# A change to a kernel

A Trainium2 kernel in raw Bass. Each change is traced through the code before it is run; then its result is given, and at the end why.

## The inputs

From the reference program:

~~~python
kernel_name = 'mk_vit_tower_cls_d2_tok_img1024_r4_761f64'
~~~

The reference program's inputs, by name, type and shape:

~~~text
x: float32 [16, 3, 96, 96]
cls_tok: float32 [1, 1, 256]
L0_tok_Wp: float32 [768, 256]
L0_tok_bp: float32 [256]
L0_tok_ln1_g: float32 [768]
L0_tok_ln1_b: float32 [768]
L0_tok_ln2_g: float32 [256]
L0_tok_ln2_b: float32 [256]
L0_attn_Wq: float32 [256, 256]
L0_attn_bq: float32 [256]
L0_attn_Wk: float32 [256, 256]
L0_attn_bk: float32 [256]
L0_attn_Wv: float32 [256, 256]
L0_attn_bv: float32 [256]
L0_attn_Wo: float32 [256, 256]
L0_attn_bo: float32 [256]
L0_ffn_centroids: float32 [8, 256]
L0_ffn_ln_g: float32 [8, 256]
L0_ffn_ln_b: float32 [8, 256]
L0_ffn_w1: float32 [8, 1024, 256]
L0_ffn_b1: float32 [8, 1024]
L0_ffn_w2: float32 [8, 256, 1024]
L0_ffn_b2: float32 [8, 256]
L1_attn_w_q: float32 [256, 256]
L1_attn_w_k: float32 [256, 256]
L1_attn_w_v: float32 [256, 256]
L1_attn_w_o: float32 [256, 256]
L1_ffn_router_w: float32 [256, 8]
L1_ffn_router_b: float32 [8]
L1_ffn_w1: float32 [8, 256, 2048]
L1_ffn_w2: float32 [8, 1024, 256]
~~~

## The kernel

This version passes the check below. Parts that the changes do not touch are left out, as marked.

~~~python
from contextlib import ExitStack
import numpy as np
import concourse.bass as bass
from concourse import mybir
P = 128
IMAGES, CHANNELS, SIDE, PATCH = 16, 3, 96, 16
GRID = SIDE // PATCH
SEQ = GRID * GRID + 1
TOKENS = IMAGES * SEQ
TILES = -(-TOKENS // P)
ROWS = TILES * P
D = 256
DC = D // P
# ... lines 14 to 16 left out
PAIRS = IMAGES // 2
PW = 2 * SEQ
# ... lines 19 to 22 left out
WIN = P
# ... lines 24 to 27 left out
EPS = 1e-5
SCALE = HD ** -0.5
NEG = -1e30
HALF_EVEN = 12582912.0
# ... lines 32 to 36 left out
AX = mybir.AxisListType
def constant_columns():
    p = np.arange(P)[:, None]
    token = np.arange(ROWS).reshape(TILES, P).T
    inv_freq = 1.0 / 10000.0 ** (np.arange(0, HD, 2, dtype=np.float32) / HD)
    angle = np.outer(np.arange(SEQ, dtype=np.float32), inv_freq.astype(np.float32))
# ... lines 43 to 45 left out
    causal = np.where(np.arange(SEQ)[None, :] > q[:, None], NEG, 0.0)
    valid = (token < TOKENS)
    image = np.where(valid, token // SEQ, -1)
    is_patch = valid & (token % SEQ != 0)
    flat = np.arange(ROWS)
    tables = {
        "ident": np.eye(P),
# ... lines 53 to 57 left out
        "head2": ((p // SEQ) == (np.arange(D)[None, :] // HD) % 2),
        "of_image": (image[:, :, None] == np.arange(IMAGES)).reshape(P, -1),
# ... lines 60 to 64 left out
        "first": np.broadcast_to(EXPERTS - np.arange(EXPERTS), (P, EXPERTS)),
# ... lines 66 to 70 left out
    row_tables = {
        "image_of": (flat // SEQ)[None, :] == np.arange(IMAGES)[:, None],
        "patch_row": np.pad(np.stack([(flat % SEQ == 0), (flat % SEQ != 0)]), ((0, IMAGES - 2), (0, 0))),
    }
    where, at = {}, 0
    for name, table in tables.items():
        where[name] = (at, at + table.shape[1])
        at += table.shape[1]
# ... lines 79 to 82 left out
def vit_tower(nc, xp, cls_ln2b, Wp, ln1, bp, ln2_g, const, const_rows, wa0, ba0, wo0, bo0, cent, w1_0, w2_0, par_0, b2_0,
              wa1, router, router_b, w1_1, w2_1, out):
    with ExitStack() as ctx:
        def sb(name, shape, dt=F32):
            return ctx.enter_context(nc.sbuf_tensor(name, shape, dt))
        def sem(name):
            return ctx.enter_context(nc.semaphore(name))
# ... lines 90 to 92 left out
        def table(name, rows=P):
            a, b = CONST_AT[name]
            return cst[0:rows, a:b]
        cst_rows = sb("cst_rows", CONST_ROWS.shape)
        image_of, patch_row = cst_rows[:, 0:ROWS], cst_rows[0:2, ROWS:2 * ROWS]
        ident = table("ident")
        identb = sb("identb", [P, P], BF16)
        causal_b = sb("causal_b", [P, 8 * SEQ], BF16)
        patches = sb("patches", [P, TILES, PD])
        wide = sb("wide", [P, IMAGES * D])
        patchT = wide[:, 0:PC * ROWS].rearrange("p (c n) -> p c n", n=ROWS)
# ... lines 104 to 121 left out
        xd, z = xd_z[:, 0], xd_z[:, 1]
        vT = xd_z[:].rearrange("p a t d -> p (a t d)")[:, 0:DC * IMAGES * 2 * SEQ].rearrange(
            "p (c i o k) -> p c i o k", c=DC, i=IMAGES, o=2)
        xT = sb("xT", [P, DC, ROWS])
        oT = sb("oT", [P, DC, ROWS])
        xqb = sb("xqb", [P, TILES, D], BF16)
        xTb = sb("xTb", [P, DC, ROWS], BF16)
        mv3 = sb("mv3", [P, 3, TILES, 2])
        veps3 = sb("veps3", [P, 3, TILES])
        rstd3 = sb("rstd3", [P, 3, TILES])
        stats = sb("stats", [P, TILES, 3, 6])
        mv = sb("mv", [P, TILES, 2])
        veps = sb("veps", [P, TILES])
        rstd = sb("rstd", [P, TILES])
        stat2 = sb("stat2", [P, TILES, 3])
# ... lines 137 to 142 stand in the diff
        invT = sb("invT", [P, ROWS])
        wsum = sb("wsum", [P, 4])
        wmean = sb("wmean", [P, 4])
        wscale = sb("wscale", [P, 4])
        qk_scale = sb("qk_scale", [P, 1])
        qr, kr = (patches[:].rearrange("p t d -> p (t d)")[:, i * DC * ROWS:(i + 1) * DC * ROWS].rearrange("p (c n) -> p c n", n=ROWS)
                  for i in range(2))
        qW = sb("qW", [P, 2, DC, 2, QPAD])
        kM = sb("kM", [P, 2, DC, 2, 4, SEQ])
        vM = sb("vM", [PW, 2, 2, D])
        sc = sb("sc", [P, 2, 2, 8 * SEQ])
        prob = sb("prob", [P, 2, HEADS, SEQ])
# ... lines 155 to 184 left out
        hid = patches[:].rearrange("p t d -> p (t d)")[:, 2 * DC * ROWS:2 * DC * ROWS + FC * WIN].rearrange("p (f n) -> p f n", n=WIN)
        act_a = sb("act_a", [P, 2, WIN])
        zw = sb("zw", [P, 2, D])
        psum = ctx.enter_context(nc.psum_tensor("psum", [P, 8, 512], F32))
        block = None
        S = {}
        def s(name):
            if name not in S:
                S[name] = sem(name)
            return S[name]
        class Chain:
# ... lines 196 to 201 left out
            def post(self, ins):
                ins.then_inc(self.sem, 1)
                self.n += 1
                return self.n
            def until(self, ticket):
                self.eng.wait_ge(self.sem, ticket)
# ... lines 208 to 216 left out
        def loads(sp):
# ... lines 218 to 224 left out
            for dst, src in ((bp_s, bp), (ln2g_s, ln2_g)):
                sp.dma_start(dst[:], src.rearrange("(a d) -> a d", a=1).to_broadcast([P, D])).then_inc(s("in_rows"), 16)
# ... lines 227 to 232 left out
            sp.dma_start(bo0_s[:], bo0.rearrange("(a d) -> a d", a=1).to_broadcast([P, D])).then_inc(s("in_attn0"), 16)
# ... lines 234 to 236 left out
            sp.dma_start(routerb_s[:], router_b.rearrange("(a d) -> a d", a=1).to_broadcast([P, EXPERTS])).then_inc(s("in_moe1"), 16)
            sp.wait_ge(s("zeros"), 1)
            for slots in (slots_in, slots_out):
                sp.dma_start(slots[:, :].rearrange("(w p) d -> p w d", p=P),
                             zero[:].rearrange("p (o d) -> p o d", o=1).to_broadcast([P, SLOTS // P, D])).then_inc(s("slots_zeroed"), 16)
        ZEROED = 32
        def norm_vector(dve, do, src, dst, tag, eps_done, prepare=None):
            made, counted = {}, {}
            for i in range(TILES + 2):
                if i < TILES and prepare is not None:
                    made[i] = do.post(prepare(i))
                if 1 <= i <= TILES:
                    if prepare is not None:
                        do.until(made[i - 1])
                    counted[i - 1] = do.post(nc.vector.bn_stats(stats[:, i - 1, 0, :], src[:, i - 1, :]))
                if i >= 2:
                    do.until(counted[i - 2])
                    last = do.post(nc.vector.bn_aggr(mv[:, i - 2, :], stats[:, i - 2, 0:1, :]))
            do.until(last)
            nc.vector.tensor_scalar(veps[:], mv[:, :, 1], EPS, None, ALU.add).then_inc(s("veps_ready"), 1)
            dve.wait_ge(s("rstd_ready"), eps_done)
            for i in range(TILES):
                nc.vector.tensor_scalar(dst[:, i, :], src[:, i, :], mv[:, i, 0:1], rstd[:, i:i + 1],
                                        ALU.subtract, ALU.mult).then_inc(s(tag), 1)
        EMBED_STAGES = ([("patch", 0), ("patch", 1), ("patch_norm", 0), ("patch", 2), ("patch_norm", 1), ("patch", 3),
                         ("patch_norm", 2), ("patch", 4), ("patch_norm", 3), ("patch_norm", 4)]
                        + [("y", 0), ("h", 0), ("y", 1), ("x", 0), ("h", 1), ("y", 2), ("x", 1), ("h", 2), ("y", 3), ("x", 2),
                           ("h", 3), ("y", 4), ("x", 3), ("h", 4), ("x", 4)])
        POWERS_OF = {"patch": 0, "y": 1, "h": 2}
        NORMS = 3 * TILES
        EMBED_POWERS = [stage for stage in EMBED_STAGES if stage[0] in POWERS_OF]
# ... lines 268 to 273 stand in the diff
            def rstd_of(kind, i):
                return rstd3[:, POWERS_OF[kind], i:i + 1]
            def statistics(kind, i, src, groups=1):
                width = src.shape[-1] // groups
                for g in range(groups):
                    counted = do.post(nc.vector.bn_stats(stats[:, i, g, :], src[:, g * width:(g + 1) * width]))
                do.until(counted)
                do(nc.vector.bn_aggr(mv3[:, POWERS_OF[kind], i, :], stats[:, i, 0:groups, :]))
                nc.vector.tensor_scalar(veps3[:, POWERS_OF[kind], i:i + 1], mv3[:, POWERS_OF[kind], i, 1:2], EPS, None,
                                        ALU.add).then_inc(s("veps_ready"), 1)
            def power_done(kind, i):
                dve.wait_ge(s("rstd_ready"), EMBED_POWERS.index((kind, i)) + 1)
            for stage, i in EMBED_STAGES:
# ... lines 287 to 289 left out
                elif stage == "patch_norm":
                    power_done("patch", i)
                    nc.vector.tensor_scalar(patches[:, i, :], patches[:, i, :], mean_of("patch", i), rstd_of("patch", i),
                                            ALU.subtract, ALU.mult).then_inc(s("patch_normed"), 1)
                elif stage == "y":
                    if i == 0:
                        dve.wait_ge(s("in_rows"), 48)
                        dve.wait_ge(s("bias_ps"), 1)
                        nc.vector.tensor_tensor(bp_s[:], psum[:, 7, 0:D], bp_s[:], ALU.add).then_inc(s("bias_row"), 1)
                        dve.wait_ge(s("bias_row"), 1)
                    dve.wait_ge(s("y_ps"), i + 1)
                    nc.vector.tensor_tensor(x[:, i, :], psum[:, 4 + i % 2, 0:D], bp_s[:], ALU.add).then_inc(s("y_read"), 1)
                    dve.wait_ge(s("y_read"), i + 1)
                    statistics("y", i, x[:, i, :])
                elif stage == "h":
# ... lines 305 to 307 left out
                    do(nc.vector.tensor_tensor(rstd_of("y", i), rstd_of("y", i), table("is_patch")[:, i:i + 1], ALU.mult))
                    do(nc.vector.scalar_tensor_tensor(out=xd[:, i, :], in0=x[:, i, :], scalar=mean_of("y", i), in1=ln2g_s[:],
                                                      op0=ALU.subtract, op1=ALU.mult))
                    dve.wait_ge(s("cls_ps"), i + 1)
                    nc.vector.scalar_tensor_tensor(out=h[:, i, :], in0=xd[:, i, :], scalar=rstd_of("y", i), in1=psum[:, 6 + i % 2, 0:D],
                                                   op0=ALU.mult, op1=ALU.add).then_inc(s("h_made"), 1)
                    dve.wait_ge(s("h_made"), i + 1)
                    statistics("h", i, h[:, i, :])
                else:
                    power_done("h", i)
                    nc.vector.tensor_scalar(x[:, i, :], h[:, i, :], mean_of("h", i), rstd_of("h", i),
                                            ALU.subtract, ALU.mult).then_inc(s("x_attn0"), 1)
            dve.wait_ge(s("in_attn0"), 64)
            dve.wait_ge(s("x_attn0"), TILES)
            for i in range(TILES):
                last = do.post(nc.vector.tensor_tensor(h[:, i, :], h[:, i, :], bo0_s[:], ALU.add))
            do.until(last)
        def embed_gpsimd(pool):
            pool.wait_ge(s("in_first"), 16)
            for n, (kind, i) in enumerate(EMBED_POWERS):
                k = POWERS_OF[kind]
                pool.wait_ge(s("veps_ready"), n + 1)
                nc.gpsimd.tensor_tensor(rstd3[:, k, i:i + 1], veps3[:, k, i:i + 1], table("minus_half")[:, 0:1],
                                        ALU.pow).then_inc(s("rstd_ready"), 1)
        def two_banks(c):
            b = 2 * (c % 2)
            return psum[:, b:b + 2, :].rearrange("p b n -> p (b n)")[:, 0:ROWS]
        def patch_banks(i):
            b = 2 * (i % 2)
            return psum[:, b:b + 2, :].rearrange("p b n -> p (b n)")[:, 0:PD]
        def tile_bank(i):
            return psum[:, i, 0:D]
        def embed_scalar(act, do):
            act.wait_ge(s("in_embed"), 32)
            for c in range(PC):
                nc.scalar.activation(wpg_s[:, c, :], wp_s[:, c, :], ACT.Copy, scale=ln1_s[:, 0, c:c + 1]).then_inc(s("wpg_ready"), 1)
            act.wait_ge(s("in_first"), 16)
            nc.scalar.activation(identb[:], ident, ACT.Copy)
            for i in range(TILES):
                if i == 1:
                    for c in range(PC):
                        nc.scalar.activation(ln1b_s[:, c, :], ident, ACT.Identity, scale=0.0,
                                             bias=ln1_s[:, 1, c:c + 1]).then_inc(s("ln1b_ready"), 1)
                act.wait_ge(s("patchT_ps"), i + 1)
                nc.scalar.activation(patchT[:, :, i * P:(i + 1) * P], patch_banks(i).rearrange("p (c n) -> p c n", n=P),
                                     ACT.Copy).then_inc(s("patchT"), 1)
            act.wait_ge(s("in_const"), 32)
            nc.scalar.activation(causal_b[:], table("causal"), ACT.Copy).then_inc(s("identb_ready"), 1)
        def embed_tensor(pe):
            def turn(i):
# ... lines 358 to 360 left out
                for c in range(PC):
                    last = nc.tensor.transpose(patch_banks(i)[:, c * P:(c + 1) * P], patches[:, i, c * P:(c + 1) * P], ident)
                last.then_inc(s("patchT_ps"), 1)
            def embed(i):
# ... lines 365 to 369 left out
                for c in range(PC):
                    last = nc.tensor.matmul(psum[:, 4 + i % 2, 0:D], patchT[:, c, i * P:(i + 1) * P], wpg_s[:, c, :],
                                            start=(c == 0), stop=(c == PC - 1))
                last.then_inc(s("y_ps"), 1)
            def row_constants(i):
                if i >= 2:
                    pe.wait_ge(s("h_made"), i - 1)
                nc.tensor.matmul(psum[:, 6 + i % 2, 0:D], patch_row[:, i * P:(i + 1) * P], cls_s[:],
# ... lines 378 to 383 left out
            for c in range(PC):
                last = nc.tensor.matmul(psum[:, 7, 0:D], ln1b_s[:, c, :], wp_s[:, c, :], start=(c == 0), stop=(c == PC - 1))
# ... lines 386 to 400 left out
        def turn_tensor(pe, src, ready, tag):
            for i in range(TILES):
                pe.wait_ge(s(ready), i + 1)
                for c in range(DC):
                    last = nc.tensor.transpose(psum[:, i, c * P:(c + 1) * P], src[:, i, c * P:(c + 1) * P], ident)
                last.then_inc(s(tag + "_ps"), 1)
        def turn_scalar(act, dst, tag):
            for i in range(TILES):
                act.wait_ge(s(tag + "_ps"), i + 1)
                nc.scalar.activation(dst[:, :, i * P:(i + 1) * P], psum[:, i, 0:DC * P].rearrange("p (c n) -> p c n", n=P),
                                     ACT.Copy).then_inc(s(tag), 1)
        def bank(b, parts=P):
            return psum[0:parts, b, :]
# ... lines 414 to 416 left out
        def attention(layer):
            done = layer * PAIRS
            L = f"_a{layer}"
            src = xT if layer == 0 else xTb
# ... lines 421 to 456 left out
            def project_vector(dve):
                count = 0
                for n, unit in enumerate(units):
                    if unit[0] == "v" and layer == 1:
                        _, g, c, half = unit
                        dve.wait_ge(s("unit" + L), n + 1)
                        nc.vector.tensor_tensor(values_twice(c, half), twice(unit_psum(n)[:, 0:HALF]),
                                                twice(invT[:, half * HALF:(half + 1) * HALF]), ALU.mult).then_inc(s("v_read" + L), 1)
# ... lines 465 to 468 left out
                    if layer == 0:
# ... lines 470 to 472 left out
                        nc.vector.scalar_tensor_tensor(
                            out=images(sc[:, turn % 2, part, :]), in0=images(unit_psum(n)[:, 0:HALF]), scalar=ba0_s[:, g, c:c + 1],
                            in1=table("sin" if part else "cos").rearrange("p (o k) -> p o k", o=1).to_broadcast([P, IMAGES // 2, SEQ]),
                            op0=ALU.add, op1=ALU.mult).then_inc(s("qk_read" + L), 1)
                    else:
                        dst = qr if g == Q else kr
                        nc.vector.tensor_tensor(dst[:, c, half * HALF:(half + 1) * HALF], unit_psum(n)[:, 0:HALF],
                                                invT[:, half * HALF:(half + 1) * HALF], ALU.mult).then_inc(s("qk_read" + L), 1)
                    count += 1
            def project_gpsimd(pool):
                if layer == 0:
                    turn = 0
                    for unit in units:
                        if unit[0] == "qk" and unit[1] in (Q, K):
# ... lines 487 to 489 left out
                            nc.gpsimd.tensor_tensor(dst[:, c, half * HALF:(half + 1) * HALF], sc[:, turn % 2, 0, :],
                                                    sc[:, turn % 2, 1, :], ALU.add).then_inc(s("rotated"), 1)
# ... lines 492 to 498 left out
            def project_scalar(act):
                for n, unit in enumerate(units):
                    if unit[0] == "v" and layer == 0:
                        _, g, c, half = unit
                        act.wait_ge(s("unit" + L), n + 1)
                        nc.scalar.activation(values_twice(c, half), twice(unit_psum(n)[:, 0:HALF]), ACT.Identity,
                                             bias=ba0_s[:, 4, c:c + 1]).then_inc(s("v_read" + L), 1)
                    if unit[0] == "t":
                        p = unit[1]
                        act.wait_ge(s("unit" + L), n + 1)
                        nc.scalar.activation(vD[:, 2 * p:2 * p + 2, :], unit_psum(n, PW).rearrange("p (j d) -> p j d", d=D),
                                             ACT.Copy).then_inc(s("t_read" + L), 1)
# ... lines 511 to 555 left out
            def tensor(pe):
                pe.wait_ge(s("identb_ready"), 1)
# ... lines 558 to 587 left out
            def softmax_vector(dve, p, buf):
                heads = lambda a: a.rearrange("p r (n k) -> p r n k", k=SEQ)
                dve.wait_ge(s("sc_ps"), done + p + 1)
                nc.vector.reduce_max(smax[:, buf], heads(scores_psum(buf)), AX.X).then_inc(s("smax"), 1)
# ... lines 592 to 594 left out
                nc.vector.tensor_tensor(heads(sc[:, buf]), heads(scores_psum(buf)),
                                        smax[:, buf].rearrange("p r (n o) -> p r n o", o=1).to_broadcast([P, 2, 8, SEQ]),
                                        ALU.subtract).then_inc(s("sc_read"), 1)
# ... lines 598 to 603 left out
            def output_vector(dve, p, buf):
                dve.wait_ge(s("o_ps"), done + p + 1)
                nc.vector.reciprocal(srec[:], bank(6 + buf)[:, DC * PW:2 * DC * PW]).then_inc(s("srec"), 1)
# ... lines 607 to 653 left out
            def scalar(act):
                def step(p, buf):
# ... lines 656 to 663 left out
                    nc.scalar.activation(pT[:, buf], psum[0:PW, 4:6, :].rearrange("p b (g n) -> p (b g) n", n=P),
                                         ACT.Copy).then_inc(s("pT_ready"), 1)
# ... lines 666 to 674 left out
        def moe(layer):
# ... lines 676 to 686 left out
            def windows(engine, body, before=None):
                engine.wait_ge(s("table" + L), 1)
# ... lines 689 to 699 left out
            def logits_tensor(pe):
# ... lines 701 to 708 left out
                nc.tensor.matmul(bank(5)[:, 0:EXPERTS], table("earlier"), mine[:], start=True, stop=True)
                nc.tensor.matmul(bank(6)[:, 0:EXPERTS], table("ones"), mine[:], start=True, stop=True).then_inc(s("ranks" + L), 1)
            def route_vector(dve, do):
                T8 = [P, TILES, EXPERTS]
                per_expert = lambda a: a.rearrange("p (o e) -> p o e", o=1).to_broadcast(T8)
                per_row = lambda a: a.rearrange("p (t o) -> p t o", o=1).to_broadcast(T8)
                dve.wait_ge(s("logits" + L), 1)
                logits = bank(7)[:, 0:TILES * EXPERTS].rearrange("p (t e) -> p t e", e=EXPERTS)
                if layer == 0:
                    do(nc.vector.reduce_max(lmax[:], logits, AX.X))
                    ranked, top = logits, lmax
                    nc.vector.tensor_copy(gate[:], lmax[:]).then_inc(s("gate_in" + L), 1)
                else:
                    do(nc.vector.tensor_tensor(lg[:], logits, per_expert(routerb_s[:]), ALU.add))
                    do(nc.vector.reduce_max(lmax[:], lg[:], AX.X))
                    nc.vector.tensor_tensor(lexp[:], lg[:], per_row(lmax[:]), ALU.subtract).then_inc(s("gate_in" + L), 1)
                    dve.wait_ge(s("gate_exp" + L), 1)
                    do(nc.vector.reduce_max(lmax[:], lexp[:], AX.X))
                    ranked, top = lexp[:], lmax
                do(nc.vector.tensor_tensor(r1[:], ranked, per_row(top[:]), ALU.is_equal))
                do(nc.vector.tensor_tensor(r1[:], r1[:], per_expert(table("first")), ALU.mult))
                do(nc.vector.reduce_max(rsmall[:], r1[:], AX.X))
                do(nc.vector.tensor_tensor(hot[:], r1[:], per_row(rsmall[:]), ALU.is_equal))
                do(nc.vector.tensor_tensor(hot[:], hot[:], per_row(table("valid")), ALU.mult))
                nc.vector.reduce_sum(mine[:], hot[:].rearrange("p t e -> p e t"), AX.X).then_inc(s("hot" + L), 1)
                ct = cmp[:].rearrange("p (t e u) -> p t e u", e=EXPERTS, u=TILES)
                for i in range(TILES):
                    last = do.post(nc.vector.tensor_tensor(
                        ct[:, i], hot[:].rearrange("p u e -> p e u"),
                        table("tiles_before")[:, i * TILES:(i + 1) * TILES].rearrange("p (o u) -> p o u", o=1).to_broadcast([P, EXPERTS, TILES]),
                        ALU.mult))
                do.until(last)
                last = do.post(nc.vector.reduce_sum(rank[:], ct, AX.X))
                if layer == 0:
                    do(nc.vector.tensor_tensor(tokstat[:, :, 0], rstd[:], rstd[:], ALU.mult))
                    do(nc.vector.tensor_tensor(tokstat[:, :, 1], tokstat[:, :, 0], mv[:, :, 1], ALU.mult))
                    nc.vector.tensor_scalar(veps[:], tokstat[:, :, 1], EPS, None, ALU.add).then_inc(s("veps_ready"), 1)
                dve.wait_ge(s("ranks" + L), 1)
                do.until(last)
                c5 = cmp[:, 0:EXPERTS * TILES].rearrange("p (e t) -> p e t", t=TILES)
                do(nc.vector.tensor_tensor(c5, bank(6)[:, 0:EXPERTS].rearrange("p (e o) -> p e o", o=1).to_broadcast([P, EXPERTS, TILES]),
                                           table("full").rearrange("p (o t) -> p o t", o=1).to_broadcast([P, EXPERTS, TILES]), ALU.is_gt))
                ranked_in = do.post(nc.vector.tensor_tensor(rank[:], rank[:], per_expert(bank(5)[:, 0:EXPERTS]), ALU.add))
                do(nc.vector.reduce_sum(nwin[:], c5, AX.X))
                c8 = cmp[:, EXPERTS * TILES:EXPERTS * (TILES + EXPERTS)].rearrange("p (e f) -> p e f", f=EXPERTS)
                do(nc.vector.tensor_tensor(c8, table("upto").rearrange("p (e f) -> p e f", f=EXPERTS),
                                           nwin[:].rearrange("p (o f) -> p o f", o=1).to_broadcast([P, EXPERTS, EXPERTS]), ALU.mult))
                do(nc.vector.reduce_sum(wend[:], c8, AX.X))
                do(nc.vector.tensor_tensor(wbeg[:], wend[:], nwin[:], ALU.subtract))
                do.until(ranked_in)
                do(nc.vector.scalar_tensor_tensor(out=rank[:], in0=per_expert(wbeg[:]), scalar=float(WIN), in1=rank[:],
                                                  op0=ALU.mult, op1=ALU.add))
                do(nc.vector.tensor_tensor(rank[:], rank[:], hot[:], ALU.mult))
                do(nc.vector.reduce_sum(slot_f[:], rank[:], AX.X))
                nc.vector.tensor_tensor(slot_i[:], slot_f[:], table("pad_slot"), ALU.add).then_inc(s("slots" + L), 1)
                cw = cmp[:, 0:(WINDOWS + 1) * EXPERTS].rearrange("p (w e) -> p w e", e=EXPERTS)
                do(nc.vector.tensor_tensor(cw, wend[:].rearrange("p (o e) -> p o e", o=1).to_broadcast([P, WINDOWS + 1, EXPERTS]),
                                           table("window").rearrange("p (w o) -> p w o", o=1).to_broadcast([P, WINDOWS + 1, EXPERTS]), ALU.is_le))
                do(nc.vector.reduce_sum(winexp[:, 0:WINDOWS + 1], cw, AX.X))
                clipped = do.post(nc.vector.tensor_scalar(winexp_i[:, 0:WINDOWS + 1], winexp[:, 0:WINDOWS + 1], float(EXPERTS - 1), None, ALU.min))
                count = wend[:, EXPERTS - 1:EXPERTS]
                do.post(nc.vector.tensor_copy(winexp_i[:, WINDOWS + 1:WINDOWS + 2], count))
                do(nc.vector.tensor_scalar(cmp[:, 0:1], count, 0.5, 0.25, ALU.mult, ALU.add))
                do(nc.vector.tensor_scalar(winexp[:, WINDOWS + 2:WINDOWS + 3], cmp[:, 0:1], HALF_EVEN, HALF_EVEN, ALU.add, ALU.subtract))
                do.post(nc.vector.tensor_copy(winexp_i[:, WINDOWS + 2:WINDOWS + 3], winexp[:, WINDOWS + 2:WINDOWS + 3]))
                nc.vector.tensor_tensor(winexp_i[:, WINDOWS + 3:WINDOWS + 4], count,
                                        winexp[:, WINDOWS + 2:WINDOWS + 3], ALU.subtract).then_inc(s("table" + L), 1)
                if layer == 0:
                    dve.wait_ge(s("gate_exp" + L), 1)
                    do(nc.vector.tensor_scalar(gate[:], gate[:], 1.0, None, ALU.add))
                else:
                    do(nc.vector.reduce_sum(gate[:], lexp[:], AX.X))
                do(nc.vector.reciprocal(gate[:], gate[:]))
            def route_scalar(act):
                act.wait_ge(s("gate_in" + L), 1)
                if layer == 0:
                    nc.scalar.activation(gate[:], gate[:], ACT.Exp, scale=-1.0).then_inc(s("gate_exp" + L), 1)
                    act.wait_ge(s("rstd_ready"), NORMS + 2)
                    for i in range(TILES):
                        nc.scalar.activation(xd[:, i, :], x[:, i, :], ACT.Copy, scale=rstd[:, i:i + 1]).then_inc(s("inner_normed"), 1)
                else:
                    nc.scalar.activation(lexp[:], lexp[:], ACT.Exp).then_inc(s("gate_exp" + L), 1)
            def dispatch_gpsimd(pool):
                rows = xd if layer == 0 else x
# ... lines 793 to 806 left out
                nc.gpsimd.tensor_tensor(stored[:], table("ones")[0:1, 0:1], table("ones")[0:1, 0:1], ALU.mult).then_inc(s("all_stored"), 1)
# ... lines 808 to 813 left out
            def is_first(u):
                return isinstance(u, int) and u == 0
            def weights_sync(sp):
                def expert_of(u, b):
                    return sp.value_load(winexp_i[0:1, bass.ds(u * 2 + b, 1)], min_val=0, max_val=EXPERTS - 1)
                def load_rows(u, b):
                    if not is_first(u):
                        sp.wait_ge(s(f"xw_used{b}" + L), u)
                    sp.dma_start(xw[:, b, :], slots_in[bass.ds((u * 2 + b) * WIN, WIN), :]).then_inc(s(f"xw_in{b}" + L), 16)
                    if layer == 0:
                        e = expert_of(u, b)
                        if not is_first(u):
                            sp.wait_ge(s(f"xwT_ready{b}" + L), u)
                        sp.dma_start(par_s[:, b, 0:2 * DC], par_0[bass.ds(e, 1), :, 0:2 * DC].rearrange("e p n -> (e p) n")).then_inc(s(f"xw_in{b}" + L), 16)
                def load_w1(u, b, e):
                    if not is_first(u):
                        sp.wait_ge(s("hid_ps" + L), (u * 2 + b - 1) * FC)
                    sp.dma_start(w1_s[:, b, 0:DC * F1], w1[bass.ds(e, 1), :, :].rearrange("e p n -> (e p) n")).then_inc(s(f"w1_in{b}" + L), 16)
                def load_w2(u, b, e):
                    if not is_first(u):
                        sp.wait_ge(s(f"w2_used{b}" + L), u)
                    if layer == 0:
                        sp.dma_start(par_s[:, b, 2 * DC:], par_0[bass.ds(e, 1), :, 2 * DC:].rearrange("e p n -> (e p) n")).then_inc(s(f"b1_in{b}" + L), 16)
                    sp.dma_start(w2_s[:, b, :, :].rearrange("p f n -> p (f n)"), w2[bass.ds(e, 1), :, :].rearrange("e p n -> (e p) n")).then_inc(s(f"w2_in{b}" + L), 16)
                    if layer == 0:
                        if not is_first(u):
                            sp.wait_ge(s(f"z_ready{b}" + L), u)
                        sp.dma_start(b2_s[:, b, :], b2_0[bass.ds(e, 1), :].to_broadcast([P, D])).then_inc(s(f"b2_in{b}" + L), 16)
                def before():
# ... lines 843 to 849 stand in the diff
                    load_rows(*following(u, b))
# ... lines 851 to 858 stand in the diff
                return bank(7 * b)[:, 0:DC * P]
            ROWS_IN = 32 if layer == 0 else 16
            def expert_tensor(pe):
                def turn_rows(u, b):
                    pe.wait_ge(s(f"xw_in{b}" + L), u * ROWS_IN + ROWS_IN)
                    if not is_first(u):
                        pe.wait_ge(s(f"xwT_ready{b}" + L), u)
                    for c in range(DC):
                        last = nc.tensor.transpose(turned_rows(b)[:, c * P:(c + 1) * P], xw[:, b, c * P:(c + 1) * P], ident)
                    last.then_inc(s(f"xw_used{b}" + L), 1)
                def window(u, b):
# ... lines 870 to 873 left out
                    for f in range(FC):
                        reused(pe, s("hid_ready" + L), w * FC + max(f - 3, 0))
                        for part in range(1 + layer):
                            for k in range(DC):
                                last = nc.tensor.matmul(bank(1 + f % 4)[:, part * WIN:(part + 1) * WIN],
# ... lines 879 to 884 left out
                    for f in range(FC):
                        pe.wait_ge(s("hid_ready" + L), w * FC + f + 1)
                        last = nc.tensor.matmul(bank(5 + b)[:, 0:D], hid[:, f, :], w2_s[:, b, f, :], start=(f == 0), stop=(f == FC - 1))
                    last.then_inc(s(f"w2_used{b}" + L), 1)
                windows(pe, window, lambda: turn_rows(0, 0))
            def expert_vector(dve, do):
                def rows_out(u, b):
                    dve.wait_ge(s(f"xw_used{b}" + L), u + 1)
                    if not is_first(u):
                        dve.wait_ge(s("hid_ps" + L), (u * 2 + b - 1) * FC)
                    turned = turned_rows(b).rearrange("p (c n) -> p c n", n=P)
                    if layer == 0:
                        dve.wait_ge(s(f"xw_in{b}" + L), u * ROWS_IN + ROWS_IN)
                        for c in range(DC):
                            last = nc.vector.tensor_scalar(xwT[:, b, c, :], turned[:, c, :], par_s[:, b, c:c + 1], par_s[:, b, DC + c:DC + c + 1],
                                                           ALU.mult, ALU.add)
# ... lines 901 to 903 left out
                def window(u, b):
                    w = u * 2 + b
                    if layer == 1:
                        for f in range(FC):
                            dve.wait_ge(s("act_ready" + L), w * FC + f + 1)
                            nc.vector.tensor_tensor(hid[:, f, :], bank(1 + f % 4)[:, WIN:2 * WIN], act_a[:, f % 2, :],
# ... lines 910 to 913 left out
                    if layer == 0:
                        dve.wait_ge(s(f"b2_in{b}" + L), u * 16 + 16)
                        nc.vector.tensor_tensor(zw[:, b, :], bank(5 + b)[:, 0:D], b2_s[:, b, :], ALU.add).then_inc(s(f"z_ready{b}" + L), 1)
                    else:
                        nc.vector.tensor_copy(zw[:, b, :], bank(5 + b)[:, 0:D]).then_inc(s(f"z_ready{b}" + L), 1)
                windows(dve, window, lambda: rows_out(0, 0))
            def expert_scalar(act):
                def window(u, b):
# ... lines 922 to 924 left out
                    for f in range(FC):
                        act.wait_ge(s("hid_ps" + L), w * FC + f + 1)
                        src = bank(1 + f % 4)[:, 0:WIN]
                        if layer == 0:
                            if f == 0:
                                reused(act, s(f"w2_used{1 - b}" + L), u + b)
                            last = nc.scalar.activation(hid[:, f, :], src, ACT.Relu, bias=par_s[:, b, 2 * DC + f:2 * DC + f + 1])
                            last.then_inc(s("hid_ready" + L), 1)
                        else:
                            reused(act, s("hid_ready" + L), w * FC + max(f - 1, 0))
                            nc.scalar.activation(act_a[:, f % 2, :], src, ACT.Silu).then_inc(s("act_ready" + L), 1)
# ... lines 936 to 939 left out
        def quant_weights_scalar(act):
            act.wait_ge(s("in_attn1"), 16)
            for g in range(4):
                last = nc.scalar.activation(z[:, g, :].rearrange("p (k n) -> p k n", k=DC)[:, :, 0:P], wa1_s[:, :, g, 0:P], ACT.Abs,
                                            accum_out=stat2[:, g, 0:1])
            return last
        def quant_weights_vector(dve, do):
            dve.wait_ge(s("in_attn1"), 16)
            ab = wscaleabs().rearrange("p (k g n) -> p k g n", k=DC, g=4)
            for g in range(4):
                do(nc.vector.tensor_reduce(wsum[:, g:g + 1], wa1_s[:, :, g, :], AX.XY, ALU.add, apply_absolute_value=True))
            nc.vector.tensor_copy(wscale[:], wsum[:]).then_inc(s("wsum_ready"), 1)
            dve.wait_ge(s("wsum_ps"), 1)
            do(nc.vector.tensor_scalar(wmean[:], bank(7)[:, 0:4], 1.0 / (D * D), 1e-5, ALU.mult, ALU.max))
            do(nc.vector.reciprocal(wscale[:], wmean[:]))
            do(nc.vector.tensor_tensor(qk_scale[:], wmean[:, 0:1], wmean[:, 1:2], ALU.mult))
            do(nc.vector.tensor_scalar(qk_scale[:], qk_scale[:], SCALE, None, ALU.mult))
            for g in range(4):
                dst = ab[:, :, g, :]
                do(nc.vector.tensor_scalar(dst, wa1_s[:, :, g, :], wscale[:, g:g + 1], HALF_EVEN, ALU.mult, ALU.add))
                do(nc.vector.tensor_scalar(dst, dst, HALF_EVEN, 1.0, ALU.subtract, ALU.min))
                last = nc.vector.tensor_scalar(wq1_s[:, :, g, :], dst, -1.0, None, ALU.max)
                if g < 3:
                    do(last)
            last.then_inc(s("wq1_ready"), 1)
        def wscaleabs():
            return wide[:, 0:DC * 4 * D]
# ... lines 967 to 1027 stand in the diff
            loads(sp)
            moe0[4](sp)
            moe1[4](sp)
            for i in range(TILES):
                n = min(P, TOKENS - i * P)
                sp.wait_ge(s("out_ready"), i + 1)
                sp.dma_start(out[i * P:i * P + n, :], h[0:n, i, :]).then_inc(s("out_stored"), 16)
            sp.wait_ge(s("out_stored"), 16 * TILES)
        @block.gpsimd
        def _(pool):
            powers = [NORMS]
            def power():
                pool.wait_ge(s("veps_ready"), powers[0] + 1)
                nc.gpsimd.tensor_tensor(rstd[:], veps[:], table("minus_half"), ALU.pow).then_inc(s("rstd_ready"), 1)
                powers[0] += 1
            embed_gpsimd(pool)
            pool.wait_ge(s("in_const"), 32)
            attn0[2](pool)
            power()
            power()
# ... lines 1048 to 1053 stand in the diff
            moe1[3](pool)
        @block.scalar
        def _(act):
            do = Chain(act, "act_own")
            embed_scalar(act, do)
            turn_scalar(act, xT, "turn_a0")
            attn0[3](act)
            turn_scalar(act, xT, "turned_m0")
            moe0[2](act)
            moe0[7](act)
            quant_scalar(act, "_x1")
            attn1[3](act)
            quant_scalar(act, "_o1")
# ... lines 1067 to 1069 left out
        @block.tensor
        def _(pe):
            embed_tensor(pe)
            pe.wait_ge(s("turn_a0"), TILES)
            pe.wait_ge(s("in_attn0"), 64)
            attn0[0](pe)
            turn_tensor(pe, x, "x_moe0", "turned_m0")
            moe0[0](pe)
# ... lines 1078 to 1093 stand in the diff
            turn_tensor(pe, x, "x_moe1", "turned_m1")
            moe1[0](pe)
            moe1[5](pe)
        @block.vector
        def _(dve):
            do = Chain(dve, "dve_own")
            embed_vector(dve, do)
            attn0[1](dve, do)
            def add_projection(i):
                dve.wait_ge(s("finished_a0"), i + 1)
                return nc.vector.tensor_tensor(h[:, i, :], tile_bank(i), h[:, i, :], ALU.add)
            norm_vector(dve, do, h, x, "x_moe0", NORMS + 1, add_projection)
# ... lines 1106 to 1108 left out
            for i in range(TILES):
                last = do.post(nc.vector.tensor_tensor(h[:, i, :], h[:, i, :], x[:, i, :], ALU.add))
            do.until(last)
            def add_expert(back):
                def add(i):
                    dve.wait_ge(s(f"z_back{i}"), back)
                    return nc.vector.scalar_tensor_tensor(out=h[:, i, :], in0=z[:, i, :], scalar=gate[:, i:i + 1], in1=h[:, i, :],
                                                          op0=ALU.mult, op1=ALU.add)
# ... lines 1117 to 1134 stand in the diff
                return nc.vector.scalar_tensor_tensor(out=h[:, i, :], in0=tile_bank(i), scalar=rsmall[:, i:i + 1], in1=h[:, i, :],
                                                      op0=ALU.mult, op1=ALU.add)
            norm_vector(dve, do, h, x, "x_moe1", NORMS + 6, add_projection1)
            moe1[1](dve, do)
            moe1[6](dve, do)
            for i in range(TILES):
                dve.wait_ge(s(f"z_back{i}"), 32)
                nc.vector.scalar_tensor_tensor(out=h[:, i, :], in0=z[:, i, :], scalar=gate[:, i:i + 1], in1=h[:, i, :],
                                               op0=ALU.mult, op1=ALU.add).then_inc(s("out_ready"), 1)
def kernel(**inputs):
# ... lines 1145 to 1151 left out
    patches = a["x"].reshape(IMAGES, CHANNELS, GRID, PATCH, GRID, PATCH).transpose(0, 2, 4, 3, 5, 1).reshape(IMAGES, SEQ - 1, PD)
    xp = np.zeros((ROWS, PD), np.float32)
    xp[:TOKENS].reshape(IMAGES, SEQ, PD)[:, 1:] = patches
# ... lines 1155 to 1195 left out
    return got.results[0]["out"].reshape(IMAGES, SEQ, D)
~~~

## The check

Each version is built for the chip and then run in the instruction-level simulator with its race detector on. The run must end, and the outputs must be finite and agree with the reference within bounds. A version can fail by a data race, a semaphore race, a deadlock, NaN or inf, wrong values, a read of memory that it has not written, or a refusal by the build. The simulator fills memory that was never written with NaN and refuses most reads of bytes that still belong to an earlier tile. The race detector takes semaphore waits and drains, with what follows from them, as order. Queue order serves between TensorE's matmuls and transposes, except in the row-tile case below; on another engine it does not order a compute instruction's write after an earlier compute instruction's read, whatever the distance. It also counts as data races, when nothing orders them, two engines on one PSUM bank and 32-partition quadrant, reads included; two matmuls from different row tiles of one tiling mode into one bank and quadrant; and two Pool instructions in which different Q7 cores both read or both write the same 16 partitions, the cores being counted from each operand's start partition. A wait on an engine's compute instruction covers its earlier compute instructions. Most reads of SBUF or PSUM bytes last written under another tensor's name are refused, padding included.

## Change 1, to the kernel above

~~~diff
--- before.py
+++ after.py
@@ -137,6 +137,9 @@
         img = sb("img", [IMAGES, 8])
         tokstat = sb("tokstat", [P, TILES, 2])
         amax = sb("amax", [P, TILES])
+        high = sb("high", [P, TILES])
+        low = sb("low", [P, TILES])
+        minus_half_even = sb("minus_half_even", [P, 1])
         inv_s = sb("inv_s", [P, TILES])
         act_s = sb("act_s", [P, TILES])
         spread = sb("spread", [P, TILES, P])
@@ -268,6 +271,7 @@
         def embed_vector(dve, do):
             nc.vector.memset(zero[:], 0.0).then_inc(s("zeros"), 1)
             do(nc.vector.memset(oT[:], 0.0))
+            do(nc.vector.memset(minus_half_even[:], -HALF_EVEN))
             do(nc.vector.memset(qW[:], 0.0))
             def mean_of(kind, i):
                 return mv3[:, POWERS_OF[kind], i, 0:1]
@@ -843,7 +847,6 @@
                     e = expert_of(0, 0)
                     load_w1(0, 0, e)
                     load_w2(0, 0, e)
-                    load_w1(0, 1, expert_of(0, 1))
                     sp.wait_ge(s("dispatched" + L), 16 * TILES)
                     load_rows(0, 0)
                 def load(u, b):
@@ -851,8 +854,7 @@
                     if is_first(u) and b == 0:
                         return
                     e = expert_of(u, b)
-                    if not is_first(u):
-                        load_w1(u, b, e)
+                    load_w1(u, b, e)
                     load_w2(u, b, e)
                 windows(sp, load, before)
             def turned_rows(b):
@@ -967,61 +969,106 @@
         def quant_weights_tensor(pe):
             pe.wait_ge(s("wsum_ready"), 1)
             nc.tensor.matmul(bank(7)[:, 0:4], table("ones"), wscale[:], start=True, stop=True).then_inc(s("wsum_ps"), 1)
-        def quant_vector(dve, do, src, tag, power):
+        def quant_vector(dve, do, tile, tag, power, whole=None):
+            if whole is not None:
+                do(nc.vector.tensor_tensor(tokstat[:, :, 0], rstd[:], rstd[:], ALU.mult))
+                nc.vector.tensor_tensor(stat2[:, :, 1], tokstat[:, :, 0], mv[:, :, 1], ALU.mult).then_inc(s("stat" + tag), 1)
+                do.post(nc.vector.tensor_reduce(high[:], whole, AX.X, ALU.max))
+                extremes = do.post(nc.vector.tensor_reduce(low[:], whole, AX.X, ALU.min))
+                dve.wait_ge(s("img_ps" + tag), 1)
+                nc.vector.tensor_scalar(img[:, 1:2], bank(7)[0:IMAGES, 1:2], 1.0 / SEQ, None, ALU.mult).then_inc(s("img" + tag), 1)
+            else:
+                for i in range(TILES):
+                    dve.wait_ge(s("finished_a1"), i + 1)
+                    counted = do.post(nc.vector.bn_stats(stats[:, i, 0, :], tile(i)))
+                for i in range(TILES):
+                    do.until(counted - TILES + 1 + i)
+                    last = do.post(nc.vector.bn_aggr(mv[:, i, :], stats[:, i, 0:1, :]))
+                do.until(last)
+                do(nc.vector.tensor_tensor(stat2[:, :, 1], mv[:, :, 0], mv[:, :, 0], ALU.mult))
+                do.post(nc.vector.tensor_tensor(stat2[:, :, 1], stat2[:, :, 1], mv[:, :, 1], ALU.add))
+                nc.vector.tensor_copy(stat2[:, :, 0], mv[:, :, 0]).then_inc(s("stat" + tag), 1)
+                for i in range(TILES):
+                    do.post(nc.vector.tensor_reduce(high[:, i:i + 1], tile(i), AX.X, ALU.max))
+                    extremes = do.post(nc.vector.tensor_reduce(low[:, i:i + 1], tile(i), AX.X, ALU.min))
+                dve.wait_ge(s("img_ps" + tag), 1)
+                do(nc.vector.tensor_scalar(img[:, 0:2], bank(7)[0:IMAGES, 0:2], 1.0 / SEQ, None, ALU.mult))
+                do(nc.vector.tensor_tensor(img[:, 3:4], img[:, 0:1], img[:, 0:1], ALU.mult))
+                nc.vector.tensor_tensor(img[:, 1:2], img[:, 1:2], img[:, 3:4], ALU.subtract).then_inc(s("img" + tag), 1)
+            dve.wait_ge(s("tok_ps" + tag), 1)
+            of_token = bank(7)[:, 8:8 + 2 * TILES].rearrange("p (t a) -> p t a", a=2)
+            nc.vector.tensor_scalar(veps[:], of_token[:, :, 1], 0.0, EPS, ALU.max, ALU.add).then_inc(s("veps_ready"), 1)
+            do.until(extremes)
+            if whole is None:
+                do(nc.vector.tensor_copy(tokstat[:, :, 0], of_token[:, :, 0]))
+                do.post(nc.vector.tensor_tensor(high[:], high[:], tokstat[:, :, 0], ALU.subtract))
+                do(nc.vector.tensor_tensor(low[:], tokstat[:, :, 0], low[:], ALU.subtract))
+            else:
+                do(nc.vector.tensor_scalar(low[:], low[:], -1.0, None, ALU.mult))
+            do(nc.vector.tensor_tensor(high[:], high[:], low[:], ALU.max))
+            dve.wait_ge(s("rstd_ready"), power)
+            do(nc.vector.tensor_tensor(amax[:], high[:], rstd[:], ALU.mult))
+            do(nc.vector.tensor_scalar(amax[:], amax[:], 1e-5, None, ALU.max))
+            do.post(nc.vector.reciprocal(act_s[:], amax[:]))
+            nc.vector.tensor_scalar(inv_s[:], amax[:], 1.0 / 127.0, None, ALU.mult).then_inc(s("inverse" + tag), 1)
+            scaled = do.post(nc.vector.tensor_scalar(act_s[:], act_s[:], 127.0, None, ALU.mult))
             for i in range(TILES):
-                do(nc.vector.bn_stats(stats[:, i, 0, :], src[:, i, :]))
-            for i in range(TILES):
-                do(nc.vector.bn_aggr(mv[:, i, :], stats[:, i, 0:1, :]))
-            do(nc.vector.tensor_copy(stat2[:, :, 0:2], mv[:]))
-            nc.vector.tensor_tensor(stat2[:, :, 2], mv[:, :, 0], mv[:, :, 0], ALU.mult).then_inc(s("stat" + tag), 1)
-            dve.wait_ge(s("img_ps" + tag), 1)
-            do(nc.vector.tensor_scalar(img[:, 0:3], bank(6)[0:IMAGES, 0:3], 1.0 / SEQ, None, ALU.mult))
-            do(nc.vector.tensor_tensor(img[:, 3:4], img[:, 0:1], img[:, 0:1], ALU.mult))
-            do(nc.vector.tensor_tensor(img[:, 4:5], img[:, 1:2], img[:, 2:3], ALU.add))
-            do(nc.vector.tensor_tensor(img[:, 4:5], img[:, 4:5], img[:, 3:4], ALU.subtract))
-            do(nc.vector.tensor_scalar(img[:, 4:5], img[:, 4:5], 0.0, None, ALU.max))
-            nc.vector.tensor_copy(img[:, 1:2], img[:, 4:5]).then_inc(s("img" + tag), 1)
-            dve.wait_ge(s("tok_ps" + tag), 1)
-            do(nc.vector.tensor_copy(tokstat[:], bank(7)[:, 0:2 * TILES].rearrange("p (t a) -> p t a", a=2)))
-            nc.vector.tensor_scalar(veps[:], tokstat[:, :, 1], EPS, None, ALU.add).then_inc(s("veps_ready"), 1)
-            dve.wait_ge(s("rstd_ready"), power)
-            for i in range(TILES):
-                do(nc.vector.tensor_scalar(z[:, i, :], src[:, i, :], tokstat[:, i, 0:1], rstd[:, i:i + 1], ALU.subtract, ALU.mult))
-            do(nc.vector.tensor_reduce(amax[:], z, AX.X, ALU.max, apply_absolute_value=True))
-            do(nc.vector.tensor_scalar(amax[:], amax[:], 1e-5, None, ALU.max))
-            do(nc.vector.tensor_scalar(inv_s[:], amax[:], 1.0 / 127.0, None, ALU.mult))
-            do(nc.vector.reciprocal(act_s[:], amax[:]))
-            do(nc.vector.tensor_scalar(act_s[:], act_s[:], 127.0, None, ALU.mult))
-            for i in range(TILES):
-                do(nc.vector.tensor_scalar(z[:, i, :], z[:, i, :], act_s[:, i:i + 1], HALF_EVEN, ALU.mult, ALU.add))
-                do(nc.vector.tensor_scalar(z[:, i, :], z[:, i, :], HALF_EVEN, 127.0, ALU.subtract, ALU.min))
-                last = nc.vector.tensor_scalar(xqb[:, i, :], z[:, i, :], -128.0, None, ALU.max)
-                if i < TILES - 1:
-                    do(last)
-            last.then_inc(s("xq" + tag), 1)
+                if whole is None:
+                    normed = do.post(nc.vector.tensor_scalar(z[:, i, :], tile(i), tokstat[:, i, 0:1], rstd[:, i:i + 1], ALU.subtract, ALU.mult))
+                else:
+                    normed = do.post(nc.vector.tensor_scalar(z[:, i, :], tile(i), rstd[:, i:i + 1], None, ALU.mult))
+            do.until(scaled)
+            first = normed - TILES + 1
+            for i in range(TILES + 1):
+                if i < TILES:
+                    do.until(first + i)
+                    rounded = do.post(nc.vector.tensor_scalar(z[:, i, :], z[:, i, :], act_s[:, i:i + 1], HALF_EVEN, ALU.mult, ALU.add))
+                if i > 0:
+                    do.until(rounded - 1 if i < TILES else rounded)
+                    nc.vector.tensor_scalar(z[:, i - 1, :], z[:, i - 1, :], HALF_EVEN + 127.0, HALF_EVEN - 128.0,
+                                            ALU.min, ALU.max).then_inc(s("rounded" + tag), 1)
         def quant_tensor(pe, tag):
+            first = 1 if tag == "_x1" else 0
             pe.wait_ge(s("stat" + tag), 1)
             for i in range(TILES):
-                last = nc.tensor.matmul(bank(6)[0:IMAGES, 0:3], table("of_image")[:, i * IMAGES:(i + 1) * IMAGES], stat2[:, i, :],
+                last = nc.tensor.matmul(bank(7)[0:IMAGES, first:2], table("of_image")[:, i * IMAGES:(i + 1) * IMAGES], stat2[:, i, first:2],
                                         start=(i == 0), stop=(i == TILES - 1))
             last.then_inc(s("img_ps" + tag), 1)
             pe.wait_ge(s("img" + tag), 1)
             for i in range(TILES):
-                last = nc.tensor.matmul(bank(7)[:, 2 * i:2 * i + 2], image_of[:, i * P:(i + 1) * P], img[:, 0:2],
+                last = nc.tensor.matmul(bank(7)[:, 8 + 2 * i + first:8 + 2 * i + 2], image_of[:, i * P:(i + 1) * P], img[:, first:2],
                                         start=True, stop=True)
             last.then_inc(s("tok_ps" + tag), 1)
-            pe.wait_ge(s("xq" + tag), 1)
-            pe.wait_ge(s("identb_ready"), 1)
-            for c in range(DC):
+            if tag == "_x1":
+                pe.wait_ge(s("spread"), 1)
                 for i in range(TILES):
-                    last = nc.tensor.transpose(turned_bf16(c)[:, i * P:(i + 1) * P], xqb[:, i, c * P:(c + 1) * P], identb[:])
+                    last = nc.tensor.transpose(two_banks(0)[:, i * P:(i + 1) * P], spread[:, i, :], ident)
+                last.then_inc(s("invT_ps"), 1)
+            for i in range(TILES):
+                pe.wait_ge(s("xq" + tag), i + 1)
+                if i >= 2:
+                    pe.wait_ge(s("xqT" + tag), i - 1)
+                for c in range(DC):
+                    last = nc.tensor.transpose(turned_bf16(i)[:, c * P:(c + 1) * P], xqb[:, i, c * P:(c + 1) * P], identb[:])
                 last.then_inc(s("xqT_ps" + tag), 1)
-        def turned_bf16(c):
-            return psum[:, 4 + c, :].bitcast(BF16)[:, 0:ROWS]
+        def turned_bf16(i):
+            return psum[:, 5 + i % 2, :].bitcast(BF16)[:, 0:DC * P]
         def quant_scalar(act, tag):
-            for c in range(DC):
-                act.wait_ge(s("xqT_ps" + tag), c + 1)
-                nc.scalar.activation(xTb[:, c, :], turned_bf16(c), ACT.Copy).then_inc(s("xqT" + tag), 1)
+            def whole_numbers(i):
+                act.wait_ge(s("rounded" + tag), i + 1)
+                nc.scalar.activation(xqb[:, i, :], z[:, i, :], ACT.Identity, bias=minus_half_even[:]).then_inc(s("xq" + tag), 1)
+            def channel_major(i):
+                act.wait_ge(s("xqT_ps" + tag), i + 1)
+                nc.scalar.activation(xTb[:, :, i * P:(i + 1) * P], turned_bf16(i).rearrange("p (c n) -> p c n", n=P),
+                                     ACT.Copy).then_inc(s("xqT" + tag), 1)
+            if tag == "_x1":
+                act.wait_ge(s("invT_ps"), 1)
+                nc.scalar.activation(invT[:], two_banks(0), ACT.Copy).then_inc(s("invT_ready"), 1)
+            whole_numbers(0)
+            for i in range(1, TILES):
+                whole_numbers(i)
+                channel_major(i - 1)
+            channel_major(TILES - 1)
         block = ctx.enter_context(nc.Block())
         @block.sync
         def _(sp):
@@ -1048,6 +1095,8 @@
             moe0[3](pool)
             power()
             power()
+            pool.wait_ge(s("inverse_x1"), 1)
+            nc.gpsimd.tensor_copy(spread[:], inv_s[:].rearrange("p (t o) -> p t o", o=1).to_broadcast([P, TILES, P])).then_inc(s("spread"), 1)
             attn1[2](pool)
             power()
             power()
@@ -1078,16 +1127,12 @@
             quant_weights_tensor(pe)
             moe0[5](pe)
             quant_tensor(pe, "_x1")
-            pe.wait_ge(s("spread"), 1)
-            for i in range(TILES):
-                last = nc.tensor.transpose(two_banks(0)[:, i * P:(i + 1) * P], spread[:, i, :], ident)
-            last.then_inc(s("invT_ps"), 1)
             pe.wait_ge(s("invT_ready"), 1)
-            pe.wait_ge(s("xqT_x1"), DC)
+            pe.wait_ge(s("xqT_x1"), TILES)
             attn1[0](pe)
             quant_tensor(pe, "_o1")
-            pe.wait_ge(s("xqT_o1"), DC)
             for i in range(TILES):
+                pe.wait_ge(s("xqT_o1"), i + 1)
                 for c in range(DC):
                     last = nc.tensor.matmul(tile_bank(i), xTb[:, c, i * P:(i + 1) * P], wq1_s[:, c, 3, :], start=(c == 0), stop=(c == DC - 1))
                 last.then_inc(s("y_attn1"), 1)
@@ -1117,18 +1162,10 @@
                 return add
             norm_vector(dve, do, h, x, "x_attn1", NORMS + 3, add_expert(16))
             dve.wait_ge(s("x_attn1"), TILES)
-            quant_vector(dve, do, x, "_x1", NORMS + 4)
-            do(nc.vector.tensor_copy(veps[:], inv_s[:]))
-            nc.vector.tensor_copy(spread[:], inv_s[:].rearrange("p (t o) -> p t o", o=1).to_broadcast([P, TILES, P])).then_inc(s("spread"), 1)
-            dve.wait_ge(s("invT_ps"), 1)
-            nc.vector.tensor_copy(invT[:], two_banks(0)).then_inc(s("invT_ready"), 1)
+            quant_vector(dve, do, lambda i: x[:, i, :], "_x1", NORMS + 4, whole=x[:])
             dve.wait_ge(s("invT_ready"), 1)
             attn1[1](dve, do)
-            for i in range(TILES):
-                dve.wait_ge(s("finished_a1"), i + 1)
-                last = do.post(nc.vector.tensor_copy(xd[:, i, :], tile_bank(i)))
-            do.until(last)
-            quant_vector(dve, do, xd, "_o1", NORMS + 5)
+            quant_vector(dve, do, tile_bank, "_o1", NORMS + 5)
             do(nc.vector.tensor_scalar(rsmall[:], inv_s[:], wmean[:, 3:4], None, ALU.mult))
             def add_projection1(i):
                 dve.wait_ge(s("y_attn1"), i + 1)
~~~

### Trace

1. The hunks in order.
 - New SBUF: `high`, `low` [128,5] and `minus_half_even` [128,1], 44 bytes per partition.
 - `embed_vector`: one memset of `minus_half_even`.
 - `before()` loses `load_w1(0, 1, ...)`; `load` now calls `load_w1` unconditionally (`w1_s`, `w1_in1`).
 - `quant_vector`, `quant_tensor`, `quant_scalar` are rewritten: bank 7 columns 0:2 and 8:18, bf16 transposes in banks 5 and 6, `invT` transposes in banks 0 and 1; semaphores `rounded`, `xq`, `xqT_ps`, `xqT`, `inverse`, `spread`, `invT_ps`, `invT_ready`.
 - Pool takes over the `spread` copy.
 - PE loses the `spread` block and waits on `xqT` per tile.
 - Vector loses the `veps`, `spread` and `invT` copies and the copy of `tile_bank` to `xd`.

2. `minus_half_even`: who writes it before ACT reads it as `bias`? The memset goes through `do`, long before any `rounded` increment, and ACT waits `rounded` i+1 first. The value -12582912 is exact in fp32. Clamping to [HALF_EVEN-128, HALF_EVEN+127] and then adding the bias gives whole numbers that bf16 holds exactly. Closed.

3. Weight loads. Does dropping the early `load_w1(0, 1)` starve window (0,1)? `load(0,0)` runs `load_rows(0,1)` and returns. `load(0,1)` first runs `load_rows` for the following window (1,0), which waits `xw_used0` >= 1 and, in layer 0, `xwT_ready0` >= 1. These come from `turn_rows(0, 0)` and `rows_out(0, 0)`, passed as the `before` callbacks; neither needs `w1_s[:, 1]`. Then `load_w1(0, 1, e)` runs, `is_first` skips its wait, and `w1_in1` gets its same first 16. There is no cycle and no changed count. The body of `windows` is left out.

4. `_x1` statistics. `tokstat` becomes rstd² under `do`; `stat2[:, :, 1]` becomes rstd²·var, the second moment of the already zero-mean `x`. PE writes `bank(7)[0:16, 1:2]` over five matmuls, start at i=0, stop at i=4. DVE reads that column after `img_ps`, writes `img[:, 1:2]`, and PE writes columns 9, 11, 13, 15, 17. DVE reads only `of_token[:, :, 1]`, the same columns, so column 8+2i is never read unwritten. Each tok matmul is a closed group with start=True, so bits cleared in the bank matter to nothing. Closed.

5. `_o1` statistics. bn_stats and the reductions read banks 0 to 4 after `finished_a1`. Tickets `counted - 4 + i` are consecutive, so i=0 waits the first and i=4 the last. mean² is written under `do`, var is added by `do.post`, and the mean copy carries `stat_o1`; a wait on it covers the earlier post. PE then writes bank 7 only, while DVE reads banks 0 to 4. Each VectorE instruction has one PSUM tensor; `tokstat` is copied to SBUF before being subtracted. Closed.

6. The extremes. `do.until(extremes)` covers both reductions. `high - tokstat` is posted, `tokstat - low` goes through `do`, and that wait covers the post. `max` and `amax` go through `do` after `rstd_ready` reaches NORMS+4 or NORMS+5, which match Pool's two `power()` calls before and after `attn1[2]`. Ordered.

7. The scales, quoted in order:
 `do.post(nc.vector.reciprocal(act_s[:], amax[:]))`
 `nc.vector.tensor_scalar(inv_s[:], amax[:], 1.0 / 127.0, ...).then_inc(s("inverse" + tag), 1)`
 `scaled = do.post(nc.vector.tensor_scalar(act_s[:], act_s[:], 127.0, ...))`
 Is there a wait between the reciprocal's write of `act_s` and its read by the third line? `do.post` only increments and returns a ticket, which is discarded. The second line increments `inverse`, which DVE does not wait on. The last `until` is that of the `amax` clamp, before the reciprocal. The next is `do.until(scaled)`, after the read. So a read after write, and a write after write, on `act_s` stand on DVE queue order alone, with one instruction between.
 The Trainium skill's VectorE page says the drain does not make a same-engine read after write safe and that a semaphore is needed, but also that in its measurement one intervening Vector op removed the stale read. That is a chip measurement; the detector takes waits and drains as order, with queue order granted to TensorE. The same code waits even at longer distances: `do.until(first + i)` stands between `normed` and `rounded`, five instructions apart. This pair has no such line. The suspicion stays, with the detector's treatment of the intervening op the only uncertainty.

8. Rounding. For i=0, `rounded` waits `first`; at i=1, `until(rounded - 1)` covers tile 0 before the clamp writes in place; at i=5 it waits `rounded` for tile 4. Write after read is covered here.

9. The transposes. i=0 goes to bank 5, i=1 to bank 6; i=2 waits `xqT` >= 1, i=4 waits >= 3. ACT runs whole 0, whole 1, major 0, whole 2, major 1 and so on. PE at i=2 needs `xq` 3 and `xqT` 1, both reachable. There is no cycle, and ACT's read of a bank is over before PE rewrites it.

10. `spread`: Pool waits `inverse_x1`, copies SBUF to SBUF, PE waits `spread`, ACT evacuates banks 0 and 1 into `invT`, and DVE and PE wait `invT_ready`. The later rewrite of `inv_s` in `_o1` follows that chain. Closed.

11. The final projection writes `tile_bank(i)` after `xqT_o1` >= i+1. Does DVE still read bank i? Every `normed` is issued before the first clamp, whose completion feeds `rounded`, `xq` and `xqT`, so those reads are covered. `z` shares bytes with `vT`, but PE reaches layer 1's projection only after `xqT_x1` >= 5, when ACT has read `z`. Closed.

12. Weighing. Banks, counts, arithmetic and waits close, save `act_s` in step 7, present on every schedule and met first in `_x1`. The doubt is whether one intervening Vector instruction is accepted for a read after write. The forecast is a data race on `act_s`.

Verdict before the run: it fails with a data race (chance of passing: 39 in 100).

### Result

The version failed with a data race.

~~~text
RaceCondition: Single-core race (core 0)
READ(act_s) without proper synchronization with prior op WRITE(act_s) which is DVE instruction #293, but this READ is only synchronized with DVE instructions through #292.
Prior Instruction I-3608 : DVE Reciprocal wait:S[dve_own]>=151 out=[dt.float32@act_s_set:[[5, 128], [1, 5]]] in=[dt.float32@amax_set:[[5, 128], [1, 5]]]  update:S[dve_own]++1
Current Instruction I-3610 : DVE TensorScalarPtr out=[dt.float32@act_s_set:[[5, 128], [1, 5]]] in=[dt.float32@act_s_set:[[5, 128], [1, 5]], 127] op0=AluOpType.mult reverse0=False op1=AluOpType.bypass reverse1=False apply_transpose=False is_tensor_scalar_addr=False is_scalar_tensor_tensor=False is_tensor_tensor_scan=False negate_second_output=False  update:S[dve_own]++1
~~~

## Trying a fix

Step 7 found it. DVE #293 is the Reciprocal I-3608, and its wait `S[dve_own]>=151` is its own; I-3610, the multiply by 127, reads `act_s` covered only through #292. The repair must wait on the reciprocal's increment before that read.

~~~diff
--- before.py
+++ after.py
@@ -1010,5 +1010,5 @@
             do(nc.vector.tensor_tensor(amax[:], high[:], rstd[:], ALU.mult))
             do(nc.vector.tensor_scalar(amax[:], amax[:], 1e-5, None, ALU.max))
-            do.post(nc.vector.reciprocal(act_s[:], amax[:]))
+            do(nc.vector.reciprocal(act_s[:], amax[:]))
             nc.vector.tensor_scalar(inv_s[:], amax[:], 1.0 / 127.0, None, ALU.mult).then_inc(s("inverse" + tag), 1)
             scaled = do.post(nc.vector.tensor_scalar(act_s[:], act_s[:], 127.0, None, ALU.mult))
~~~

As elsewhere in the printed code, `do` increments the chain once and waits for it, so the reciprocal has finished before the in-place multiply reads and rewrites `act_s`, in `_x1` and `_o1` alike. Ticket counts and SBUF stay the same, and the new wait depends on no other engine, so no cycle arises. The other printed reads after writes of `quant_vector` are covered. The remaining risk is a fault later in the run that this race hid, perhaps beside left-out lines. Chance of passing: 87 in 100.

The patched version passed the check.

The run confirms that with the wait the check finds no race on `act_s`, and no hidden fault appeared; the patched version was not run on a chip. That `do` posts and waits rests on left-out lines of `Chain`, and the pass agrees with it. The patch cures the fault. Its wait also stands before the `inv_s` multiply, which does not need it. The repair did not have to wait on the reciprocal's own increment: a wait on that of the `inv_s` multiply, placed before the `act_s` multiply, covers the reciprocal too.

## Why change 1 failed

The deciding rule comes from the check's description, and the message confirms it: on DVE, waits and drains count as order; queue order does not, not even with another Vector instruction in between. The passing kernel wrapped the reciprocal in `do(...)`, which waited.

On a chip the effect is unsettled (not run). The VectorE page measured that one intervening DVE op removes the stale read, and one intervenes here, but for other instructions; it also says the compiler treats such a read as needing a semaphore.

The trace in hindsight. The forecast was right. Step 7 decided it; its one doubt, whether an intervening Vector op counts as order for the detector, is settled: it does not. Step 6 is false where it says "`max` and `amax` go through `do` after `rstd_ready`": the `ALU.max` of `high` and `low` is issued before `dve.wait_ge(s("rstd_ready"), power)`; the product and clamp into `amax` follow it. This changes no ordering. Step 12's "met first in `_x1`" is likely; the message names no tag. Step 3 rests on the unprinted `following` and the left-out body of `windows`; the patched version keeps the change's order of those loads and passes.

To carry over. When a Vector sequence trades waiting calls for bare posts, check that a wait or a drain that covers the post stands before each later read or overwrite of its output, even when another instruction on the same engine stands between them. A wait on a later compute instruction of that engine covers the post too.
